# A change to a kernel

A Trainium2 kernel in raw Bass. Each change is traced through the code before it is run; then its result is given, and at the end why.

## The inputs

The reference program's inputs, by name, type and shape:

~~~text
x: float32 [32, 56, 128]
ctx_1024: float32 [32, 1500, 128]
mask_BxSxS2_if1: int32 [32, 56, 1500]
g_xattn: float32 [2]
g_ffn: float32 [2]
L0_xattn_qw: float32 [128, 128]
L0_xattn_qb: float32 [128]
L0_xattn_kw: float32 [128, 128]
L0_xattn_kb: float32 [128]
L0_xattn_vw: float32 [128, 128]
L0_xattn_vb: float32 [128]
L0_xattn_ow: float32 [128, 128]
L0_xattn_ob: float32 [128]
L0_ffn_w_ln1: float32 [128]
L0_ffn_Wq: float32 [128, 1024]
L0_ffn_Wkva: float32 [128, 48]
L0_ffn_Wkvb: float32 [16, 512]
L0_ffn_Wo: float32 [1024, 128]
L0_ffn_w_ln2: float32 [128]
L0_ffn_Wgate: float32 [128, 8]
L0_ffn_expert_bias: float32 [8]
L0_ffn_Wg: float32 [8, 128, 64]
L0_ffn_Wu: float32 [8, 128, 64]
L0_ffn_Wd: float32 [8, 64, 128]
L0_ffn_sWg: float32 [1, 128, 64]
L0_ffn_sWu: float32 [1, 128, 64]
L0_ffn_sWd: float32 [1, 64, 128]
L1_xattn_Wq: float32 [128, 128]
L1_xattn_bq: float32 [128]
L1_xattn_Wk: float32 [128, 128]
L1_xattn_bk: float32 [128]
L1_xattn_Wv: float32 [128, 128]
L1_xattn_bv: float32 [128]
L1_xattn_Wo: float32 [128, 128]
L1_xattn_bo: float32 [128]
L1_ffn_Wr: float32 [128, 8]
L1_ffn_W1: float32 [8, 128, 512]
L1_ffn_b1: float32 [8, 512]
L1_ffn_W2: float32 [8, 512, 128]
L1_ffn_b2: float32 [8, 128]
~~~

## The kernel

This version passes the check below. Parts that the changes do not touch are left out, as marked.

~~~python
from contextlib import ExitStack
import numpy as np
import concourse.bass as bass
from concourse import mybir
F32 = mybir.dt.float32
I32 = mybir.dt.int32
U32 = mybir.dt.uint32
BF16 = mybir.dt.bfloat16
ALU = mybir.AluOpType
ACT = mybir.ActivationFunctionType
AX = mybir.AxisListType
C = 128
T = 56
# ... lines 14 to 16 left out
PAIRS = H // 2
ROWS = 2 * T
KC = 125
KCH = KEYS // KC
SB = 3
SW = KEYS // SB
# ... lines 23 to 31 left out
HF = 16
NOPE = 32
ROPE = 32
RANK = 16
KD = RANK + ROPE
THETA = 100000.0
E = 8
I0 = 64
F1 = 512
FB = F1 // C
# ... lines 42 to 46 left out
    def sem(name):
        mine.append(nc.alloc_semaphore(ph + name))
        return mine[-1]
# ... lines 50 to 54 left out
def norm_phase(nc, res, src_gate, want_rms, ph):
    XT, XN, UPD = res["XT"], res["XN"], res["UPD"]
    tokens = res["tokens"]
    W, N = chunks_of(tokens)
    with ExitStack() as ctx:
        sem = phase_semaphores(nc, ctx, ph)
        sb = lambda n, s: ctx.enter_context(nc.sbuf_tensor(ph + n, s, F32))
# ... lines 62 to 81 left out
        def cols(n):
# ... lines 83 to 139 left out
        sem = phase_semaphores(nc, ctx, ph)
# ... lines 141 to 158 left out
            dve.tensor_copy(res["identb"][:, :], res["ident"][:, :]).then_inc(made, 1)
# ... lines 160 to 163 left out
def xattn_phase(nc, res, w, mask, ph):
    XN, UPD, B = res["XN"], res["UPD"], res["B"]
    tokens = res["tokens"]
    masked = mask is not None
    W, N = chunks_of(tokens)
    PARTS = SLOTS * 2 * DH
    DEPTH = PARTS + 2
    HALF = PAIRS // 2
    VD = 2 * DH + 1
    with ExitStack() as ctx:
        sem = phase_semaphores(nc, ctx, ph)
        sb = lambda n, s, d=F32: ctx.enter_context(nc.sbuf_tensor(ph + n, s, d))
        pb = lambda n, s: ctx.enter_context(nc.psum_tensor(ph + n, s, F32))
# ... lines 177 to 191 left out
        mx = sb("mx", [ROWS, PAIRS])
        mpart = sb("mpart", [ROWS, PAIRS, 2], BF16)
        pT = sb("pT", [KC, 2, KCH * ROWS])
# ... lines 195 to 236 left out
        s_done = sem("s_done")
        s_taken = sem("s_taken")
# ... lines 239 to 243 left out
        p_ready = sem("p_ready")
# ... lines 245 to 252 left out
        out_done = sem("out_done")
        out_taken = sem("out_taken")
# ... lines 255 to 328 left out
        def _(pool):
# ... lines 330 to 335 left out
            def split_keys(b):
                for u in range(SB):
                    cols = slice(u * SW, (u + 1) * SW)
# ... lines 339 to 376 left out
        def _(pe):
            def keys(b, s, u):
                pe.matmul(misc_ps[:, 0:SW], wk[:, :], ctxT[:, s, u * SW:(u + 1) * SW], start=True, stop=True).then_inc(k_done, 1)
            def taken_keys(b, u):
                pe.wait_ge(k32_ready, SB * b + u + 1)
            def values(s, u):
                for jj in range(VJ):
                    j = u * VJ + jj
                    mm = pe.matmul(misc_ps[0:KC, jj * C:(jj + 1) * C], ctxT[:, s, j * KC:(j + 1) * KC], wv[:, :], start=True, stop=True)
                mm.then_inc(v_done, 1)
            def sum_penalties(b):
                pe.wait_ge(pen0_ready, b + 1)
                for j in range(KCH):
                    mm = pe.matmul(misc_ps[:, 0:T], ones[0:KC, 0:C], pen0[:, j, :], start=(j == 0), stop=(j == KCH - 1))
                mm.then_inc(live_done, 1)
            def place_queries(b):
                if masked:
                    pe.wait_ge(qlive_ready, b + 1)
                for p in range(PAIRS):
                    for part in range(3):
                        x = qlive[:, part, :] if masked else qpart[:, part, bass.ds(b * T, T)]
                        mm = pe.matmul(misc_ps[0:PARTS, p * T:(p + 1) * T], res["qsel"][:, part, p, :], x, start=(part == 0), stop=(part == 2))
                mm.then_inc(qpack_done, 1)
            def turn_maxima(b, g):
                pe.wait_ge(mpart_ready, 2 * b + g + 1)
                for tt in range(HALF):
                    mm = pe.matmul(misc_ps[PARTS:DEPTH, tt * ROWS:(tt + 1) * ROWS], mpart[:, g * HALF + tt, :], res["identb"][0:ROWS, 0:ROWS], start=True, stop=True)
                mm.then_inc(mT_done, 1)
            def row_scores(i, s, t, first):
# ... lines 406 to 412 left out
                for k in range(SB):
                    mm = pe.matmul(score_ps[0:ROWS, k, 0:SW], qpack[0:PARTS, s, t, :, :].rearrange("x h q -> x (h q)"), kpack[0:PARTS, s, t, k * SW:(k + 1) * SW], start=True, stop=True)
                mm.then_inc(s_done, 1)
            def key_scores(b, s, t, first):
# ... lines 417 to 422 left out
                for k in range(SB):
# ... lines 424 to 426 left out
                    for jj in range(TB):
                        j = k * TB + jj
                        mm = pe.matmul(sT_ps[0:KC, k, jj * ROWS:(jj + 1) * ROWS], kpack[:, s, t, j * KC:(j + 1) * KC], qpack[:, s, t, :, :].rearrange("x h q -> x (h q)"),
                                       start=not masked, stop=(not masked or jj == TB - 1))
                mm.then_inc(t_done, 1)
            def weigh(b, s, t, first):
# ... lines 433 to 439 left out
                for j in range(KCH):
                    g = j % 4
                    mm = pe.matmul(pv_ps[32 * g:32 * g + 32, (t % HALF) * ROWS:(t % HALF + 1) * ROWS], vx[:, s, j, t, :], pT[:, t % 2, j * ROWS:(j + 1) * ROWS], start=(j < 4), stop=(j >= KCH - 4))
                mm.then_inc(pv_done, 1)
            def select(b):
                pe.wait_ge(pv_taken, 2 * b + 2)
                for t in range(PAIRS):
                    mm = pe.matmul(misc_ps[0:ROWS, t * VD:(t + 1) * VD], pv_sb[:, t // HALF, (t % HALF) * ROWS:(t % HALF + 1) * ROWS], res["groupsum"][:, :], start=True, stop=True)
                mm.then_inc(sel_done, 1)
            def turn(b):
                pe.wait_ge(onrm_ready, b + 1)
                pe.transpose(misc_ps[:, 0:ROWS], o_nrm[:, :, :].rearrange("r p d -> r (p d)"), res["ident"][0:ROWS, 0:ROWS]).then_inc(turn_done, 1)
            def project(b):
                pe.wait_ge(oT_ready, b + 1)
                pe.matmul(misc_ps[:, 0:T], wo[:, :], oT[:, 0:T], start=True, stop=False)
                pe.matmul(misc_ps[:, 0:T], wo[:, :], oT[:, T:ROWS], start=False, stop=True).then_inc(out_done, 1)
# ... lines 456 to 557 left out
        def _(act):
            def exps(b, t, first):
                n = PAIRS * b + t
                act.wait_ge(t_done, n + 1)
                if not (first and t < 2):
                    act.wait_ge(pv_done, n - 1)
                act.activation(pT[:, t % 2, :].rearrange("p (k w) -> p k w", k=SB), sT_ps[0:KC, :, 0:TB * ROWS], ACT.Exp).then_inc(p_ready, 1)
# ... lines 565 to 569 left out
            def take_values(b, s, u):
                act.wait_ge(v_done, SB * b + u + 1)
                act.activation(vx[:, s, u * VJ:(u + 1) * VJ, :, 0:2 * DH], misc_ps[0:KC, :].rearrange("k (j p d) -> k j p d", p=PAIRS, d=2 * DH), ACT.Copy).then_inc(v_ready, 1)
            def take_queries(b, s):
                act.wait_ge(qpack_done, b + 1)
                for hh in range(2):
                    act.activation(qpack[0:PARTS, s, :, hh, :], misc_ps[0:PARTS, 0:PAIRS * T].rearrange("x (p q) -> x p q", q=T), ACT.Copy, scale=res["slothead"][:, hh:hh + 1]).then_inc(qpack_ready, 1)
            def take_maxima(b, s, g):
                act.wait_ge(mT_done, 2 * b + g + 1)
                act.activation(qpack[PARTS:DEPTH, s, g * HALF:(g + 1) * HALF, :, :].rearrange("x p h q -> x (p h q)"), misc_ps[PARTS:DEPTH, 0:HALF * ROWS], ACT.Copy).then_inc(mT_ready, 1)
            def take_pv(b, half):
                act.wait_ge(pv_done, PAIRS * b + HALF * (half + 1))
                act.activation(pv_sb[:, half, :], pv_ps[:, 0:4 * ROWS], ACT.Copy).then_inc(pv_taken, 1)
            def take_turned(b):
                act.wait_ge(turn_done, b + 1)
                act.activation(oT[:, 0:T], misc_ps[:, 0:T], ACT.Identity, bias=bias[:, 3:4])
                act.activation(oT[:, T:ROWS], misc_ps[:, T:ROWS], ACT.Copy).then_inc(oT_ready, 1)
            def take_out(b):
                act.wait_ge(out_done, b + 1)
                act.activation(UPD[:, bass.ds(b * T, T)], misc_ps[:, 0:T], ACT.Identity, bias=bias[:, 2:3]).then_inc(out_taken, 1)
# ... lines 590 to 617 left out
            for n in range(N):
                cols = slice(n * W, (n + 1) * W)
                act.wait_ge(q32_ready, n + 1)
                act.activation(qpart[:, 0, cols], q32[:, cols], ACT.Copy).then_inc(q0_ready, 1)
                act.wait_ge(qrest_ready, n + 1)
                act.activation(qpart[:, 1, cols], q32[:, cols], ACT.Copy).then_inc(q1_ready, 1)
# ... lines 624 to 638 left out
        def _(dve):
            def take_scores(b, s, t):
                dve.wait_ge(s_done, PAIRS * b + t + 1)
                out3 = scratch[:, :].rearrange("r (k w) -> r k w", k=SB)
                if masked:
# ... lines 644 to 647 left out
                    dve.tensor_tensor_reduce(out3, score_ps[0:ROWS, :, 0:SW], m3, 1.0, -3.0e38, ALU.add, ALU.max, mx[:, t:t + 1]).then_inc(s_taken, 1)
                else:
                    dve.tensor_reduce(mx[:, t:t + 1], score_ps[0:ROWS, :, 0:SW], AX.XY, ALU.max).then_inc(s_taken, 1)
            def split_maxima(b, g):
                cols = slice(g * HALF, (g + 1) * HALF)
                n = 2 * b + g + 1
                dve.wait_ge(s_taken, PAIRS * b + (g + 1) * HALF)
                if masked:
                    dve.tensor_scalar(rowlive[:, :], mx[:, cols], MASKED / 2, None, ALU.is_gt).then_inc(rowlive_ready, 1)
                    dve.wait_ge(rowlive_ready, n)
                    dve.scalar_tensor_tensor(nmax[:, :], mx[:, cols], -1.0, rowlive[:, :], ALU.mult, ALU.mult).then_inc(nmax_ready, 1)
                    dve.wait_ge(nmax_ready, n)
                    dve.tensor_copy(mpart[:, cols, 0], nmax[:, :]).then_inc(nmax_step, 1)
                    dve.wait_ge(nmax_step, n)
                    dve.tensor_tensor(mpart[:, cols, 1], nmax[:, :], mpart[:, cols, 0], ALU.subtract).then_inc(mpart_ready, 1)
                else:
                    dve.tensor_scalar(mpart[:, cols, 0], mx[:, cols], -1.0, None, ALU.mult).then_inc(nmax_step, 1)
                    dve.wait_ge(nmax_step, n)
                    dve.scalar_tensor_tensor(mpart[:, cols, 1], mx[:, cols], -1.0, mpart[:, cols, 0], ALU.mult, ALU.subtract).then_inc(mpart_ready, 1)
            def split_keys(b, u, before):
                part = kpart[:, 0, u * SW:(u + 1) * SW]
                dve.wait_ge(k32_ready, SB * b + u + 1)
                if u == 0 and before is not None:
                    s, count = before
                    for half in range(2):
                        dve.wait_ge(kpack_dma[s][half], count)
                dve.tensor_copy(part, krest[:, u % 2, :]).then_inc(k0_ready, 1)
                dve.wait_ge(k0_ready, SB * b + u + 1)
                dve.tensor_tensor(krest[:, u % 2, :], krest[:, u % 2, :], part, ALU.subtract).then_inc(krest_ready, 1)
            def find_live(b):
# ... lines 678 to 682 left out
                dve.tensor_tensor(qlive[:, :, :], qpart[:, :, bass.ds(b * T, T)], live[:, :].unsqueeze(1).to_broadcast([C, 3, T]), ALU.mult).then_inc(qlive_ready, 1)
            def normalise(b):
                dve.wait_ge(sel_done, b + 1)
                sel = misc_ps[0:ROWS, 0:PAIRS * VD].rearrange("r (p d) -> r p d", d=VD)
                dve.reciprocal(rrow[:, :], sel[:, :, 2 * DH]).then_inc(recip_ready, 1)
                own = res["rowsel"][0:ROWS, :].unsqueeze(1).to_broadcast([ROWS, PAIRS, 2 * DH])
                dve.tensor_tensor(o_sel[:, :, :], sel[:, :, 0:2 * DH], own, ALU.mult).then_inc(osel_ready, 1)
                dve.wait_ge(recip_ready, b + 1)
                dve.wait_ge(osel_ready, b + 1)
                dve.tensor_tensor(o_nrm[:, :, :], o_sel[:, :, :], rrow[:, :].unsqueeze(2).to_broadcast([ROWS, PAIRS, 2 * DH]), ALU.mult).then_inc(onrm_ready, 1)
# ... lines 693 to 705 left out
            for n in range(N):
                dve.wait_ge(q_done, n + 1)
                cols = slice(n * W, (n + 1) * W)
                dve.tensor_scalar(q32[:, cols], misc_ps[:, 0:W], bias[:, 0:1], float(DH) ** -0.5, ALU.add, ALU.mult).then_inc(q32_ready, 1)
                dve.wait_ge(q0_ready, n + 1)
                dve.tensor_tensor(q32[:, cols], q32[:, cols], qpart[:, 0, cols], ALU.subtract).then_inc(qrest_ready, 1)
                dve.wait_ge(qrest_ready, n + 1)
                dve.wait_ge(q1_ready, n + 1)
                dve.tensor_tensor(qpart[:, 2, cols], q32[:, cols], qpart[:, 1, cols], ALU.subtract).then_inc(q2_ready, 1)
# ... lines 715 to 720 left out
def rms_phase(nc, res, src, dst, w, ph):
    W, N = chunks_of(res["tokens"])
    with ExitStack() as ctx:
        sem = phase_semaphores(nc, ctx, ph)
# ... lines 725 to 739 left out
        def _(act):
            for n in range(N):
                act.activation(sq[:, n, :], src[:, n * W:(n + 1) * W], ACT.Square).then_inc(sq_ready, 1)
# ... lines 743 to 746 left out
        def _(dve):
            for n in range(N):
                dve.wait_ge(sd_ready, n + 1)
                dve.reciprocal(sd[:, n, :], sd[:, n, :]).then_inc(rrms_ready, 1)
                dve.wait_ge(rrms_ready, n + 1)
                dve.scalar_tensor_tensor(dst[:, n * W:(n + 1) * W], src[:, n * W:(n + 1) * W], w, sd[:, n, :], ALU.mult, ALU.mult).then_inc(dst_ready, 1)
class Steps:
    def __init__(self, eng, sem):
        self.eng, self.sem, self.n = eng, sem, 0
    def __call__(self, ins):
        self.n += 1
        ins.then_inc(self.sem, 1)
        self.eng.wait_ge(self.sem, self.n)
# ... lines 760 to 768 left out
def moe_phase(nc, res, w, ph):
    HN, UPD = res["HN"], res["UPD"]
    tokens = res["tokens"]
    NT = tokens // ROWS
    W, N = chunks_of(tokens)
    G = E // 2 + 1
    units = [(n, q) for n in range(N) for q in range(G)]
    with ExitStack() as ctx:
        sem = phase_semaphores(nc, ctx, ph)
        sb = lambda n, s, d=F32: ctx.enter_context(nc.sbuf_tensor(ph + n, s, d))
        pb = lambda n, s: ctx.enter_context(nc.psum_tensor(ph + n, s, F32))
# ... lines 780 to 796 left out
        u_ps = pb("u_ps", [C, 2, 512])
# ... lines 798 to 820 left out
        def _(sp):
            for dst, src in weights:
                sp.dma_start(dst[tuple(slice(None) for _ in dst.shape)], src).then_inc(w_dma, 16)
        @block.tensor
        def _(pe):
            pe.wait_ge(w_dma, NW)
            for t in range(NT):
                mm = pe.matmul(r_ps[0:ROWS, t * E:(t + 1) * E], HN[:, t * ROWS:(t + 1) * ROWS], wgate[:, :], start=True, stop=True)
            mm.then_inc(logits_done, 1)
# ... lines 830 to 836 left out
            for k, (n, q) in enumerate(units):
# ... lines 838 to 842 left out
                pe.matmul(u_ps[0:m, k % 2, 0:W], wu[:, q, 0:m], x, start=True, stop=True).then_inc(g_done, 1)
                if k >= 2:
                    pe.wait_ge(hid_ready, k - 1)
                for tt in range(W // ROWS):
# ... lines 847 to 850 left out
                    mm = pe.transpose(c_ps[0:m, k % 2, tt * ROWS:(tt + 1) * ROWS], wide, res["ident"][0:ROWS, 0:ROWS])
                mm.then_inc(c_done, 1)
# ... lines 853 to 856 left out
        def _(pool):
            pool.wait_ge(comb_ready, 1)
            for t in range(NT):
                pool.tensor_copy(comb_wide[:, t, :].rearrange("r (e i) -> r e i", i=I0), comb[:, t, :].unsqueeze(2).to_broadcast([ROWS, E + 1, I0])).then_inc(wide_ready, 1)
        @block.scalar
        def _(act):
            act.wait_ge(max_off, 1)
            act.activation(probs[:, :, :], probs[:, :, :], ACT.Exp).then_inc(exp_ready, 1)
# ... lines 865 to 871 left out
        def _(dve):
# ... lines 873 to 878 left out
            dve.tensor_tensor(probs[:, :, :], probs[:, :, :], each(stat[:, :]), ALU.subtract).then_inc(max_off, 1)
            dve.wait_ge(exp_ready, 1)
            step(dve.tensor_reduce(stat[:, :], probs[:, :, :], AX.X, ALU.add))
            step(dve.reciprocal(stat[:, :], stat[:, :]))
            step(dve.tensor_tensor(probs[:, :, :], probs[:, :, :], each(stat[:, :]), ALU.mult))
            top_two(dve, step, probs[:, :, :], best[:, :, :], where[:, :, :], wheref[:, :, :], iota[:, :], one_hot[:, :, :, :])
            step(dve.tensor_tensor(stat[:, :], best[:, :, 0], best[:, :, 1], ALU.add))
            step(dve.reciprocal(stat[:, :], stat[:, :]))
            step(dve.tensor_tensor(one_hot[:, 0, :, :], one_hot[:, 0, :, :], one_hot[:, 1, :, :], ALU.add))
            step(dve.tensor_tensor(probs[:, :, :], probs[:, :, :], one_hot[:, 0, :, :], ALU.mult))
            step(dve.memset(comb[:, :, E:E + 1], 1.0))
            dve.tensor_tensor(comb[:, :, 0:E], probs[:, :, :], each(stat[:, :]), ALU.mult).then_inc(comb_ready, 1)
            def take(n):
                dve.wait_ge(y_done, (n + 1) * G)
                cols = slice(n * W, (n + 1) * W)
                dve.tensor_tensor(UPD[:, cols], UPD[:, cols], y_ps[:, 0:W], ALU.add).then_inc(y_taken, 1)
            for k, (n, q) in enumerate(units):
# ... lines 896 to 899 left out
                dve.tensor_tensor(hid[0:m, k % 2, :], sg[0:m, k % 2, :], u_ps[0:m, k % 2, 0:W], ALU.mult).then_inc(hu_ready, 1)
                dve.wait_ge(hu_ready, k + 1)
                dve.wait_ge(c_done, k + 1)
                dve.tensor_tensor(hid[0:m, k % 2, :], hid[0:m, k % 2, :], c_ps[0:m, k % 2, 0:W], ALU.mult).then_inc(hid_ready, 1)
# ... lines 904 to 906 left out
def expert_ffn_phase(nc, res, w, ph):
    XN, UPD = res["XN"], res["UPD"]
    tokens, B = res["tokens"], res["B"]
    W, N = chunks_of(tokens)
    BW = W // T
    with ExitStack() as ctx:
        sem = phase_semaphores(nc, ctx, ph)
        sb = lambda n, s, d=F32: ctx.enter_context(nc.sbuf_tensor(ph + n, s, d))
        pb = lambda n, s: ctx.enter_context(nc.psum_tensor(ph + n, s, F32))
# ... lines 916 to 928 left out
        wt = sb("wt", [B, 4])
# ... lines 930 to 947 left out
        hs_ready = sem("hs_ready")
# ... lines 949 to 955 left out
        def _(sp):
            for dst, src in small + [(w1, w["w1"]), (w2, w["w2"])]:
                sp.dma_start(dst[tuple(slice(None) for _ in dst.shape)], src).then_inc(w_dma, 16)
        def over_chunks(eng, chunk):
            chunk(0, True)
            if N > 1:
                with eng.Fori(1, N) as n:
                    chunk(n, False)
        @block.tensor
        def _(pe):
# ... lines 966 to 970 left out
            def up(n, e, first):
                x = XN[:, bass.ds(n * W, W)]
                for f in range(FB):
                    if not (first and e == 0):
                        pe.wait_ge(hs_ready, FB * (E * n + e - 1) + f + 1)
                    pe.matmul(h_ps[:, f, 0:W], w1[:, e, f * C:(f + 1) * C], x, start=True, stop=True).then_inc(h_done, 1)
            def down(n, e, first):
                pe.wait_ge(hs_ready, FB * (E * n + e) + FB)
                if not (first and e < 2):
                    pe.wait_ge(y_taken, E * n + e - 1)
                for f in range(FB):
                    mm = pe.matmul(y_ps[:, e % 2, 0:W], w2[:, e, f, :], hs[:, e % 2, f, :], start=(f == 0), stop=(f == FB - 1))
                mm.then_inc(y_done, 1)
            def chunk(n, first):
                for e in range(E):
# ... lines 986 to 988 left out
                    elif not first:
# ... lines 990 to 993 left out
        def _(act):
            act.wait_ge(diff_ready, 1)
            act.activation(wt[:, 0:1], wt[:, 0:1], ACT.Exp).then_inc(exp_ready, 1)
            act.wait_ge(w_dma, NW)
            def chunk(n, first):
                for e in range(E):
                    for f in range(FB):
# ... lines 1001 to 1003 left out
                        act.activation(hs[:, e % 2, f, :], h_ps[:, f, 0:W], ACT.Gelu, bias=b1[:, e, f:f + 1]).then_inc(hs_ready, 1)
            over_chunks(act, chunk)
        @block.vector
        def _(dve):
            step = Steps(dve, route)
            step(dve.memset(ones[:, :], 1.0))
            step(dve.memset(wt[:, :], 0.0))
            step(dve.tensor_reduce(pooled[:, :], XN[:, :].rearrange("c (b t) -> c b t", t=T), AX.X, ALU.add))
            dve.tensor_scalar(pooled[:, :], pooled[:, :], 1.0 / T, None, ALU.mult).then_inc(pooled_ready, 1)
# ... lines 1013 to 1015 left out
            top_two(dve, step, lg[:, :, :], best[:, :, :], where[:, :, :], wheref[:, :, :], iota[0:B, :], one_hot[:, :, :, :])
            dve.tensor_tensor(wt[:, 0:1], best[:, 0, 1:2], best[:, 0, 0:1], ALU.subtract).then_inc(diff_ready, 1)
            dve.wait_ge(exp_ready, 1)
            step(dve.tensor_scalar(wt[:, 1:2], wt[:, 0:1], 1.0, None, ALU.add))
            step(dve.reciprocal(wt[:, 2:3], wt[:, 1:2]))
            step(dve.tensor_tensor(wt[:, 3:4], wt[:, 0:1], wt[:, 2:3], ALU.mult))
            step(dve.tensor_scalar(comb[:, :], one_hot[:, 0, 0, :], wt[:, 2:3], None, ALU.mult))
            step(dve.scalar_tensor_tensor(comb[:, :], one_hot[:, 1, 0, :], wt[:, 3:4], comb[:, :], ALU.mult, ALU.add))
            dve.tensor_tensor(diag[:, :, :], comb[:, :].unsqueeze(2).to_broadcast([B, E, B]), res["ident"][0:B, 0:B].unsqueeze(1).to_broadcast([B, E, B]), ALU.mult).then_inc(diag_ready, 1)
            dve.wait_ge(spread, 1)
            dve.tensor_copy(cw[:, :, :], r_ps[:, 0:E * B].rearrange("c (e b) -> c e b", b=B)).then_inc(cw_ready, 1)
            dve.wait_ge(cw_ready, 1)
            def chunk(n, first):
                cols = bass.ds(n * W, W)
                for e in range(E):
                    k = E * n + e
                    dve.wait_ge(y_done, k + 1)
                    weight = cw[:, e, bass.ds(n * BW, BW)].unsqueeze(2).to_broadcast([C, BW, T])
                    y3 = y_ps[:, e % 2, 0:W].rearrange("c (b t) -> c b t", t=T)
                    dst = UPD[:, cols] if e == 0 else part[:, e % 2, :]
                    if e >= 2:
                        dve.wait_ge(added, (E - 1) * n + e - 2)
                    dve.scalar_tensor_tensor(dst.rearrange("c (b t) -> c b t", t=T), y3, b2[:, e:e + 1], weight, ALU.add, ALU.mult).then_inc(y_taken, 1)
                    dve.wait_ge(y_taken, k + 1)
                    if e:
                        if e >= 2:
                            dve.wait_ge(added, (E - 1) * n + e - 1)
                        dve.tensor_tensor(UPD[:, cols], UPD[:, cols], part[:, e % 2, :], ALU.add).then_inc(added, 1)
            over_chunks(dve, chunk)
def store_phase(nc, res, gate, out, ph):
    XT, UPD = res["XT"], res["UPD"]
    W, N = chunks_of(res["tokens"])
    with ExitStack() as ctx:
        sem = phase_semaphores(nc, ctx, ph)
        x_ready = sem("x_ready")
        stored = sem("stored")
        block = ctx.enter_context(nc.Block())
        @block.vector
        def _(dve):
            for n in range(N):
                cols = slice(n * W, (n + 1) * W)
                dve.scalar_tensor_tensor(XT[:, cols], UPD[:, cols], gate, XT[:, cols], ALU.mult, ALU.add).then_inc(x_ready, 1)
        @block.sync
        def _(sp):
            for n in range(N):
                sp.wait_ge(x_ready, n + 1)
                sp.dma_start(out[:, n * W:(n + 1) * W], XT[:, n * W:(n + 1) * W]).then_inc(stored, 16)
            sp.wait_ge(stored, 16 * N)
# ... lines 1064 to 1070 stand in the diff
        pb = lambda n, s: ctx.enter_context(nc.psum_tensor(ph + n, s, F32))
        wcos = sb("wcos", [C, PAIRS + 1, C])
        wsin = sb("wsin", [C, PAIRS + 1, C])
        wqn = sb("wqn", [2 * NOPE, PAIRS, C])
        wkvb = sb("wkvb", [2 * NOPE, PAIRS, 2 * RANK])
        wo = sb("wo", [2 * NOPE, PAIRS, C])
        wlat = sb("wlat", [C, 2 * RANK])
        tabs = sb("tabs", [C, 2, T])
        causal = sb("causal", [C, T])
        latsel = sb("latsel", [ROWS, 2 * RANK])
        wout = sb("wout", [C, 2, C])
        hs2 = sb("hs2", [C, 2, 2, 2, T])
        tc_ = sb("tc", [C, 2, 4, ROWS])
        ts_ = sb("ts", [C, 2, 4, ROWS])
        tck = sb("tck", [C, ROWS])
# ... lines 1086 to 1092 stand in the diff
        pT = sb("pT", [ROWS, 2, PAIRS * C])
        uT = sb("uT", [C, 2, 2 * ROWS])
        proj_ps = pb("proj_ps", [C, 4, 512])
        key_ps = pb("key_ps", [C, 512])
        s_ps = pb("s_ps", [C, 2, 512])
        u_ps = pb("u_ps", [C, 512])
        w_dma = sem("w_dma")
# ... lines 1100 to 1105 stand in the diff
        rot_a = sem("rot_a")
        rot_b = sem("rot_b")
        q_ready = sem("q_ready")
        rot_k = sem("rot_k")
# ... lines 1110 to 1116 stand in the diff
        sum_ready = sem("sum_ready")
        rec_ready = sem("rec_ready")
        p_ready = sem("p_ready")
        pT_done = sem("pT_done")
        pT_ready = sem("pT_ready")
        u_done = sem("u_done")
        u_ready = sem("u_ready")
        out_done = sem("out_done")
        out_taken = sem("out_taken")
        block = ctx.enter_context(nc.Block())
# ... lines 1127 to 1142 stand in the diff
                sp.dma_start(dst[tuple(slice(None) for _ in dst.shape)], src).then_inc(w_dma, 16)
        @block.gpsimd
        def _(pool):
# ... lines 1146 to 1172 stand in the diff
            for p in range(PAIRS):
                pe.matmul(key_ps[:, p * 2 * RANK:(p + 1) * 2 * RANK], wqn[:, p, :], wkvb[:, p, :], start=True, stop=True)
            for p in range(PAIRS):
                g = 32 * (p % 4)
# ... lines 1177 to 1358 stand in the diff
    ang = np.outer(np.arange(T, dtype=f32), freqs).astype(f32)
    cos, sin = np.cos(ang).T, np.sin(ang).T
    tabs = np.zeros((C, 2, T), f32)
    for base in (0, 64):
        tabs[base:base + RANK, 0] = 1.0
        tabs[base + RANK:base + KD, 0] = np.repeat(cos, 2, axis=0)
        tabs[base + RANK:base + KD:2, 1] = -sin
        tabs[base + RANK + 1:base + KD:2, 1] = sin
    causal = np.zeros((C, T), f32)
    for base in (0, 64):
        causal[base:base + T] = np.where(np.tril(np.ones((T, T), bool)), 0.0, -1.0e30)
    r = np.arange(ROWS)
    latsel = (r[:, None] // T == np.arange(2 * RANK)[None, :] // RANK).astype(f32)
    return {"tabs": tabs, "causal": causal, "latsel": latsel}
def lay_out_self_attention(Wq, Wkva, Wkvb, Wo):
    D = NOPE + ROPE
    q = Wq.reshape(C, PAIRS, 2, D)
    swap = np.arange(ROPE) ^ 1
    z = lambda *s: np.zeros(s, np.float32)
    wcos, wsin = z(C, PAIRS + 1, 2, 64), z(C, PAIRS + 1, 2, 64)
    wcos[:, :PAIRS, :, RANK:KD] = q[..., NOPE:]
    wsin[:, :PAIRS, :, RANK:KD] = q[..., NOPE:][..., swap]
    wcos[:, PAIRS, :, 0:KD] = Wkva[:, None, :]
    wsin[:, PAIRS, :, RANK:KD] = Wkva[:, None, RANK:][..., swap]
    wqn = q[..., :NOPE].transpose(2, 3, 1, 0).reshape(2 * NOPE, PAIRS, C)
    kvb = Wkvb.reshape(RANK, PAIRS, 2, NOPE)
    wkvb = z(2, NOPE, PAIRS, 2, RANK)
    for h in range(2):
        wkvb[h, :, :, h, :] = kvb[:, :, h, :].transpose(2, 1, 0)
    wo = Wo.reshape(PAIRS, 2, D, C)[:, :, :NOPE].transpose(1, 2, 0, 3).reshape(2 * NOPE, PAIRS, C)
    lat = Wkva[:, :RANK]
    c = np.ascontiguousarray
    return {"wcos": c(wcos.reshape(C, PAIRS + 1, C)), "wsin": c(wsin.reshape(C, PAIRS + 1, C)), "wqn": c(wqn), "wkvb": c(wkvb.reshape(2 * NOPE, PAIRS, 2 * RANK)),
            "wo0": c(wo), "wlat": c(np.concatenate([lat, lat], 1))}
def constants_xattn():
    c = np.arange(C)
    d = np.arange(2 * DH)
    rowsel = ((c[:, None] // T == d[None, :] // DH) & (c[:, None] < ROWS)).astype(np.float32)
    groupsum = (c[:, None] % 32 == np.arange(2 * DH + 1)[None, :]).astype(np.float32)
    x = np.arange(SLOTS * 2 * DH)
    part = np.array(Q_PART)[x // (2 * DH)]
    qsel = (part[None, None, None, :] == np.arange(3)[None, :, None, None]) & (
        c[:, None, None, None] == np.arange(PAIRS)[None, None, :, None] * 2 * DH + (x % (2 * DH))[None, None, None, :])
    slothead = (x[:, None] // DH % 2 == np.arange(2)[None, :]).astype(np.float32)
    return {"ident": np.eye(C, dtype=np.float32), "rowsel": rowsel, "groupsum": groupsum, "slothead": slothead, "qsel": qsel.astype(np.float32)}
def lay_out_experts0(Wg, Wu, Wd, sWg, sWu, sWd):
    z = np.zeros((C, I0), np.float32)
    pair = lambda a: a.reshape(E // 2, 2, C, I0).transpose(2, 0, 1, 3).reshape(C, E // 2, C)
# ... lines 1407 to 1409 left out
def build_program(nc, aps, out, B):
    tokens = B * T
    with ExitStack() as ctx:
        sb = lambda n, s: ctx.enter_context(nc.sbuf_tensor(n, s, F32))
        res = {"B": B, "tokens": tokens}
        for name, shape in (("XT", [C, tokens]), ("XN", [C, tokens]), ("UPD", [C, tokens]), ("HN", [C, tokens]), ("gates", [C, 4]), ("avg", [C, C]), ("eps", [C, 1]),
                            ("ident", [C, C]), ("slothead", [SLOTS * 2 * DH, 2]), ("rowsel", [C, 2 * DH]), ("groupsum", [C, 2 * DH + 1]), ("rmsw", [C, 2])):
            res[name] = sb(name, shape)
        res["identb"] = ctx.enter_context(nc.sbuf_tensor("identb", [C, C], BF16))
        res["qsel"] = ctx.enter_context(nc.sbuf_tensor("qsel", [C, 3, PAIRS, SLOTS * 2 * DH], BF16))
# ... lines 1420 to 1423 left out
        norm_phase(nc, res, gate(0), (res["rmsw"][:, 0:1], res["HN"]), "p3_")
        self_attention_phase(nc, res, aps, "p4_")
        rms_phase(nc, res, res["UPD"], res["HN"], res["rmsw"][:, 1:2], "p5_")
# ... lines 1427 to 1432 left out
def lay_out(a):
    c = np.ascontiguousarray
    a = {k: np.asarray(v) for k, v in a.items()}
    B = a["x"].shape[0]
# ... lines 1437 to 1460 left out
def kernel(**inputs):
# ... lines 1462 to 1464 left out
    B = arrays["ctxT"].shape[0]
# ... lines 1466 to 1471 left out
~~~

## The check

Each version is built for the chip and then run in the instruction-level simulator with its race detector on. The run must end, and the outputs must be finite and agree with the reference within bounds. A version can fail by a data race, a semaphore race, a deadlock, NaN or inf, wrong values, a read of memory that it has not written, or a refusal by the build. The simulator fills memory that was never written with NaN and refuses most reads of bytes that still belong to an earlier tile.

## Change 1, to the kernel above

~~~diff
--- before.py
+++ after.py
@@ -1064,7 +1064,6 @@
 def self_attention_phase(nc, res, w, ph):
     XN, HN, UPD = res["XN"], res["HN"], res["UPD"]
     NT = res["B"] // 2
-    Q = 2 * NOPE + 2 * ROPE
     with ExitStack() as ctx:
         sem = phase_semaphores(nc, ctx, ph)
         sb = lambda n, s, d=F32: ctx.enter_context(nc.sbuf_tensor(ph + n, s, d))
@@ -1086,7 +1085,8 @@
         tsk = sb("tsk", [C, ROWS])
         qp = sb("qp", [C, 2, PAIRS, ROWS + 8])
         kblk = sb("kblk", [C, 2, 2, ROWS])
-        latb = sb("latb", [ROWS, 3, 2, 2 * RANK])
+        causalb = sb("causalb", [C, T], BF16)
+        latb = sb("latb", [ROWS, 2, 2, 2 * RANK])
         s_sb = sb("s_sb", [C, 2, HF * T])
         mx = sb("mx", [C, 2, HF])
         rs = sb("rs", [C, 2, HF])
@@ -1100,6 +1100,7 @@
         zeroed = sem("zeroed")
         fold_done = sem("fold_done")
         folded = sem("folded")
+        causal_ready = sem("causal_ready")
         hs_ready = sem("hs_ready")
         proj_done = sem("proj_done")
         key_done = sem("key_done")
@@ -1110,7 +1111,6 @@
         lat_ready = sem("lat_ready")
         k_ready = sem("k_ready")
         s_done = sem("s_done")
-        s_taken = sem("s_taken")
         mx_ready = sem("mx_ready")
         sub_ready = sem("sub_ready")
         e_ready = sem("e_ready")
@@ -1127,16 +1127,22 @@
         weights = [(wcos, w["wcos"]), (wsin, w["wsin"]), (wqn, w["wqn"]), (wkvb, w["wkvb"]), (wo, w["wo0"]),
                    (wlat, w["wlat"]), (tabs, w["tabs"]), (causal, w["causal"]), (latsel, w["latsel"])]
         NW = 16 * len(weights)
-        def over_tiles(eng, tile):
+        def over_slots(eng, slot):
             for i in range(min(2, NT // 2)):
-                tile(i, 0)
-                tile(i, 1)
+                slot(i, 0)
+                slot(i, 1)
             if NT > 4:
                 with eng.Fori(2, NT // 2) as i:
-                    tile(i, 0)
-                    tile(i, 1)
-        def first(i):
-            return isinstance(i, int) and i == 0
+                    slot(i, 0)
+                    slot(i, 1)
+            slot(NT // 2, 0)
+            slot(NT // 2, 1)
+            slot(NT // 2 + 1, 0)
+        def exists(n):
+            return not isinstance(n, int) or 0 <= n < NT
+        def wait(eng, sem, value):
+            if not isinstance(value, int) or value > 0:
+                eng.wait_ge(sem, value)
         @block.sync
         def _(sp):
             for dst, src in weights:
@@ -1146,27 +1152,29 @@
             pool.memset(qp[:, :, :, :], 0.0).then_inc(zeroed, 1)
             pool.memset(kblk[:, :, :, :], 0.0).then_inc(zeroed, 1)
             pool.wait_ge(zeroed, 2)
-            def tile(i, s):
-                n = 2 * i + s
-                if not first(i):
-                    pool.wait_ge(key_done, n - 1)
-                src = HN[:, bass.ds(n * ROWS, ROWS)].rearrange("c (b t) -> c b t", t=T)
-                for twice in range(2):
-                    ins = pool.tensor_copy(hs2[:, s, :, twice, :], src)
-                ins.then_inc(hs_ready, 1)
-                pool.wait_ge(rot_k, 2 * n + 2)
-                if not first(i):
-                    pool.wait_ge(s_done, n - 1)
-                for b in range(2):
-                    for hh in range(2):
-                        half = slice(64 * hh, 64 * hh + 64)
-                        pool.tensor_tensor(kblk[half, s, b, hh * T:hh * T + T], tck[half, b * T:b * T + T], tsk[half, b * T:b * T + T], ALU.add).then_inc(k_ready, 1)
-                pool.wait_ge(k_ready, 4 * n + 4)
-                for half in range(2):
-                    pool.wait_ge(rot_b, 2 * n + half + 1)
-                    g = 4 * (1 - half)
-                    pool.tensor_tensor(qp[:, s, g:g + 4, 0:ROWS], tc_[:, half, :, :], ts_[:, half, :, :], ALU.add).then_inc(q_ready, 1)
-            over_tiles(pool, tile)
+            def add_queries(m, s, half):
+                pool.wait_ge(rot_b, 2 * m + half + 1)
+                g = 4 * (1 - half)
+                pool.tensor_tensor(qp[:, s, g:g + 4, 0:ROWS], tc_[:, half, :, :], ts_[:, half, :, :], ALU.add).then_inc(q_ready, 1)
+            def slot(i, s):
+                m = 2 * i + s
+                if exists(m):
+                    pool.wait_ge(rot_k, 2 * m + 2)
+                    wait(pool, s_done, m - 1)
+                    wait(pool, q_ready, 2 * m)
+                    for b in range(2):
+                        for hh in range(2):
+                            half = slice(64 * hh, 64 * hh + 64)
+                            pool.tensor_tensor(kblk[half, s, b, hh * T:hh * T + T], tck[half, b * T:b * T + T], tsk[half, b * T:b * T + T], ALU.add).then_inc(k_ready, 1)
+                    pool.wait_ge(k_ready, 4 * m + 4)
+                    add_queries(m, s, 0)
+                if exists(m - 2):
+                    s3 = s_sb[:, s, :].rearrange("q (h t) -> q h t", t=T)
+                    pool.wait_ge(rec_ready, m - 1)
+                    pool.tensor_tensor(s3, s3, rs[:, s, :].unsqueeze(2).to_broadcast([C, HF, T]), ALU.mult).then_inc(p_ready, 1)
+                if exists(m):
+                    add_queries(m, s, 1)
+            over_slots(pool, slot)
         @block.tensor
         def _(pe):
             pe.wait_ge(w_dma, NW)
@@ -1177,182 +1185,134 @@
                 mm = pe.matmul(u_ps[g:g + 32, (p // 4) * C:(p // 4 + 1) * C], wkvb[:, p, :], wo[:, p, :], start=True, stop=True)
             mm.then_inc(fold_done, 1)
             pe.wait_ge(folded, 2)
-            def turn(i, s):
-                n = 2 * i + s
-                pe.wait_ge(p_ready, n + 1)
-                for p in range(PAIRS):
-                    mm = pe.transpose(proj_ps[0:ROWS, p // 4, (p % 4) * C:(p % 4 + 1) * C], s_sb[:, s, p * ROWS:(p + 1) * ROWS], res["ident"][:, :])
-                mm.then_inc(pT_done, 1)
-            def project(i, s, turned):
-                n = 2 * i + s
-                tokens = HN[:, bass.ds(n * ROWS, ROWS)]
-                for half in range(2):
-                    if not (first(i) and s == 0):
-                        pe.wait_ge(rot_b, 2 * n - 1 + half)
-                    if half == 1 and turned is not None:
-                        pe.wait_ge(pT_ready, turned + 1)
-                    bank = 2 * (1 - half)
-                    for k, wt in enumerate((wcos, wsin)):
-                        for pp in range(4):
-                            mm = pe.matmul(proj_ps[:, bank + k, pp * ROWS:(pp + 1) * ROWS], wt[:, 4 * (1 - half) + pp, :], tokens, start=True, stop=True)
-                    mm.then_inc(proj_done, 1)
-                    if half == 0:
-                        pe.wait_ge(hs_ready, n + 1)
-                        if not (first(i) and s == 0):
-                            pe.wait_ge(lat_ready, 2 * n)
-                        for k, wt in enumerate((wcos, wsin)):
-                            pe.matmul(key_ps[:, k * ROWS:(k + 1) * ROWS], wt[:, PAIRS, :], tokens, start=True, stop=True)
-                        for b in range(2):
-                            mm = pe.matmul(key_ps[0:ROWS, 256 + b * 2 * RANK:256 + (b + 1) * 2 * RANK], hs2[:, s, b, :, :].rearrange("c a t -> c (a t)"), wlat[:, :], start=True, stop=True)
-                        mm.then_inc(key_done, 1)
-            def scores(i, s):
-                n = 2 * i + s
+            pe.wait_ge(causal_ready, 1)
+            def scores(n, s):
                 pe.wait_ge(q_ready, 2 * n + 2)
                 pe.wait_ge(k_ready, 4 * n + 4)
-                if not (first(i) and s == 0):
-                    pe.wait_ge(s_taken, n)
-                for p in range(PAIRS):
+                wait(pe, sub_ready, n)
+                for k in range(2):
+                    pe.matmul(s_ps[:, k, 0:8 * T].rearrange("q (h t) -> q h t", t=T), res["identb"][:, :], causalb[:, :].unsqueeze(1).to_broadcast([C, 8, T]), start=True, stop=False)
+                    for p in range(4 * k, 4 * k + 4):
+                        for b in range(2):
+                            mm = pe.matmul(s_ps[64 * b:64 * b + 64, k, (p % 4) * ROWS:(p % 4 + 1) * ROWS], qp[:, s, p, b * T:b * T + 64], kblk[:, s, b, :], start=False, stop=(p % 4 == 3))
+                mm.then_inc(s_done, 1)
+            def project(m, half):
+                bank = 2 * (1 - half)
+                tokens = HN[:, bass.ds(m * ROWS, ROWS)]
+                for k, wt in enumerate((wcos, wsin)):
+                    for pp in range(4):
+                        mm = pe.matmul(proj_ps[:, bank + k, pp * ROWS:(pp + 1) * ROWS], wt[:, bank * 2 + pp, :], tokens, start=True, stop=True)
+                mm.then_inc(proj_done, 1)
+            def slot(i, s):
+                m = 2 * i + s
+                if exists(m - 2):
+                    scores(m - 2, s)
+                if exists(m):
+                    wait(pe, rot_b, 2 * m - 1)
+                    project(m, 0)
+                    wait(pe, rot_k, 2 * m)
+                wait(pe, lat_ready, 2 * (m - 2))
+                if exists(m):
+                    for k, wt in enumerate((wcos, wsin)):
+                        mm = pe.matmul(key_ps[:, k * ROWS:(k + 1) * ROWS], wt[:, PAIRS, :], HN[:, bass.ds(m * ROWS, ROWS)], start=True, stop=True)
+                if exists(m - 2):
+                    pe.wait_ge(hs_ready, m - 1)
                     for b in range(2):
-                        mm = pe.matmul(s_ps[64 * b:64 * b + 64, p // 4, (p % 4) * ROWS:(p % 4 + 1) * ROWS], qp[:, s, p, b * T:b * T + 64], kblk[:, s, b, :], start=True, stop=True)
-                mm.then_inc(s_done, 1)
-            def finish(i, s, lat):
-                n = 2 * i + s
-                pe.wait_ge(pT_ready, n + 1)
-                if not (first(i) and s == 0):
-                    pe.wait_ge(out_taken, n)
-                for pg in range(2):
-                    for b in range(2):
-                        for g in range(4):
-                            p = 4 * pg + g
-                            mm = pe.matmul(u_ps[32 * g:32 * g + 32, pg * ROWS + b * T:pg * ROWS + b * T + T], latb[:, s, b, :], pT[:, s, p * C + 64 * b:p * C + 64 * b + T], start=True, stop=True)
-                mm.then_inc(u_done, 1)
-                pe.wait_ge(u_ready, n + 1)
-                for pg in range(2):
-                    mm = pe.matmul(u_ps[:, 256:256 + ROWS], wout[:, pg, :], uT[:, s, pg * ROWS:(pg + 1) * ROWS], start=(pg == 0), stop=(pg == 1))
-                mm.then_inc(out_done, 1)
-            def tile(i, s):
-                if not first(i):
-                    turn(i - 1, s)
-                project(i, s, None if first(i) else 2 * (i - 1) + s)
-                if s == 1:
-                    scores(i, 0)
-                elif not first(i):
-                    scores(i - 1, 1)
-                if not first(i):
-                    finish(i - 1, s, None)
-            over_tiles(pe, tile)
-            i = NT // 2 - 1
-            turn(i, 0)
-            scores(i, 1)
-            finish(i, 0, None)
-            turn(i, 1)
-            finish(i, 1, None)
+                        mm = pe.matmul(key_ps[0:ROWS, 256 + b * 2 * RANK:256 + (b + 1) * 2 * RANK], hs2[:, s, b, :, :].rearrange("c a t -> c (a t)"), wlat[:, :], start=True, stop=True)
+                if exists(m) or exists(m - 2):
+                    mm.then_inc(key_done, 1)
+                if exists(m):
+                    wait(pe, rot_b, 2 * m)
+                if exists(m - 3):
+                    pe.wait_ge(p_ready, m - 2)
+                    for p in range(PAIRS):
+                        mm = pe.transpose(proj_ps[0:ROWS, p // 4, (p % 4) * C:(p % 4 + 1) * C], s_sb[:, 1 - s, p * ROWS:(p + 1) * ROWS], res["ident"][:, :])
+                    mm.then_inc(pT_done, 1)
+                    pe.wait_ge(pT_ready, m - 2)
+                if exists(m):
+                    project(m, 1)
+                if exists(m - 3):
+                    pe.wait_ge(lat_ready, 2 * (m - 2))
+                    wait(pe, out_taken, m - 3)
+                    for pg in range(2):
+                        for b in range(2):
+                            for g in range(4):
+                                p = 4 * pg + g
+                                mm = pe.matmul(u_ps[32 * g:32 * g + 32, pg * ROWS + b * T:pg * ROWS + b * T + T], latb[:, 1 - s, b, :], pT[:, 1 - s, p * C + 64 * b:p * C + 64 * b + T], start=True, stop=True)
+                    mm.then_inc(u_done, 1)
+                    pe.wait_ge(u_ready, m - 2)
+                    for pg in range(2):
+                        mm = pe.matmul(u_ps[:, 256:256 + ROWS], wout[:, pg, :], uT[:, 1 - s, pg * ROWS:(pg + 1) * ROWS], start=(pg == 0), stop=(pg == 1))
+                    mm.then_inc(out_done, 1)
+            over_slots(pe, slot)
         @block.scalar
         def _(act):
-            def exps(i, s):
-                n = 2 * i + s
-                act.wait_ge(sub_ready, n + 1)
-                act.activation(s_sb[:, s, :], s_sb[:, s, :], ACT.Exp, scale=float(NOPE + ROPE) ** -0.5).then_inc(e_ready, 1)
-            def take_turned(i, s):
-                n = 2 * i + s
-                act.wait_ge(pT_done, n + 1)
-                if not first(i):
-                    act.wait_ge(u_done, n - 1)
-                act.activation(pT[:, s, :].rearrange("r (k w) -> r k w", k=2), proj_ps[0:ROWS, 0:2, :], ACT.Copy).then_inc(pT_ready, 1)
-            def take_u(i, s):
-                n = 2 * i + s
-                act.wait_ge(u_done, n + 1)
-                if not first(i):
-                    act.wait_ge(out_done, n - 1)
-                act.activation(uT[:, s, :], u_ps[:, 0:2 * ROWS], ACT.Copy).then_inc(u_ready, 1)
-            def tile(i, s):
-                if not first(i):
-                    take_turned(i - 1, s)
-                if s == 1:
-                    exps(i, 0)
-                elif not first(i):
-                    exps(i - 1, 1)
-                if not first(i):
-                    take_u(i - 1, s)
-            over_tiles(act, tile)
-            i = NT // 2 - 1
-            take_turned(i, 0)
-            exps(i, 1)
-            take_u(i, 0)
-            take_turned(i, 1)
-            take_u(i, 1)
+            def slot(i, s):
+                m = 2 * i + s
+                if exists(m - 2):
+                    act.wait_ge(sub_ready, m - 1)
+                    act.activation(s_sb[:, s, :], s_sb[:, s, :], ACT.Exp, scale=float(NOPE + ROPE) ** -0.5).then_inc(e_ready, 1)
+                if exists(m - 3):
+                    act.wait_ge(pT_done, m - 2)
+                    act.activation(pT[:, 1 - s, :].rearrange("r (k w) -> r k w", k=2), proj_ps[0:ROWS, 0:2, :], ACT.Copy).then_inc(pT_ready, 1)
+                if exists(m - 1):
+                    for b in range(2):
+                        src = HN[:, bass.ds((m - 1) * ROWS + b * T, T)]
+                        ins = act.activation(hs2[:, 1 - s, b, :, :], src.unsqueeze(1).to_broadcast([C, 2, T]), ACT.Copy)
+                    ins.then_inc(hs_ready, 1)
+                if exists(m - 3):
+                    act.wait_ge(u_done, m - 2)
+                    act.activation(uT[:, 1 - s, :], u_ps[:, 0:2 * ROWS], ACT.Copy).then_inc(u_ready, 1)
+            over_slots(act, slot)
         @block.vector
         def _(dve):
             dve.wait_ge(w_dma, NW)
+            dve.tensor_copy(causalb[:, :], causal[:, :]).then_inc(causal_ready, 1)
             dve.wait_ge(fold_done, 1)
             dve.tensor_copy(wcos[:, 0:PAIRS, :].rearrange("c p (h x) -> c p h x", h=2)[:, :, :, 0:RANK], key_ps[:, 0:PAIRS * 2 * RANK].rearrange("c (p h r) -> c p h r", h=2, r=RANK)).then_inc(folded, 1)
             dve.tensor_copy(wout[:, :, :], u_ps[:, 0:2 * C].rearrange("x (g c) -> x g c", c=C)).then_inc(folded, 1)
             def table(k, reps):
                 return tabs[:, k, :].unsqueeze(1).to_broadcast([C, reps, T])
-            def rotate(i, s, half):
-                n = 2 * i + s
-                dve.wait_ge(proj_done, 2 * n + half + 1)
-                if not (first(i) and s == 0):
-                    dve.wait_ge(q_ready, 2 * n - 1 + half)
+            def rotate(m, half):
+                dve.wait_ge(proj_done, 2 * m + half + 1)
+                wait(dve, q_ready, 2 * m - 1 + half)
                 for k, (dst, done) in enumerate(((tc_, rot_a), (ts_, rot_b))):
                     src = proj_ps[:, 2 * (1 - half) + k, 0:4 * ROWS].rearrange("c (m t) -> c m t", t=T)
                     dve.tensor_tensor(dst[:, half, :, :].rearrange("c p (b t) -> c (p b) t", t=T), src, table(k, 8), ALU.mult).then_inc(done, 1)
-            def keys(i, s):
-                n = 2 * i + s
-                dve.wait_ge(key_done, n + 1)
-                if not (first(i) and s == 0):
-                    dve.wait_ge(k_ready, 4 * n)
-                for k, dst in enumerate((tck, tsk)):
-                    src = key_ps[:, k * ROWS:(k + 1) * ROWS].rearrange("c (b t) -> c b t", t=T)
-                    dve.tensor_tensor(dst[:, :].rearrange("c (b t) -> c b t", t=T), src, table(k, 2), ALU.mult).then_inc(rot_k, 1)
-                if not first(i):
-                    dve.wait_ge(u_done, n - 1)
-                for b in range(2):
-                    dve.tensor_tensor(latb[:, s, b, :], key_ps[0:ROWS, 256 + b * 2 * RANK:256 + (b + 1) * 2 * RANK], latsel[:, :], ALU.mult).then_inc(lat_ready, 1)
-            def softmax_front(i, s):
-                n = 2 * i + s
+            def slot(i, s):
+                m = 2 * i + s
                 s3 = s_sb[:, s, :].rearrange("q (h t) -> q h t", t=T)
-                dve.wait_ge(s_done, n + 1)
-                if not first(i):
-                    dve.wait_ge(pT_done, n - 1)
-                dve.tensor_tensor(s_sb[:, s, :].rearrange("q (k h t) -> q k h t", k=2, t=T), s_ps[:, :, 0:4 * ROWS].rearrange("q k (h t) -> q k h t", t=T),
-                                  causal[:, :].unsqueeze(1).unsqueeze(1).to_broadcast([C, 2, 8, T]), ALU.add).then_inc(s_taken, 1)
-                dve.wait_ge(s_taken, n + 1)
-                dve.tensor_reduce(mx[:, s, :], s3, AX.X, ALU.max).then_inc(mx_ready, 1)
-                dve.wait_ge(mx_ready, n + 1)
-                dve.tensor_tensor(s3, s3, mx[:, s, :].unsqueeze(2).to_broadcast([C, HF, T]), ALU.subtract).then_inc(sub_ready, 1)
-            def softmax_back(i, s):
-                n = 2 * i + s
-                s3 = s_sb[:, s, :].rearrange("q (h t) -> q h t", t=T)
-                dve.wait_ge(e_ready, n + 1)
-                dve.tensor_reduce(rs[:, s, :], s3, AX.X, ALU.add).then_inc(sum_ready, 1)
-                dve.wait_ge(sum_ready, n + 1)
-                dve.reciprocal(rs[:, s, :], rs[:, s, :]).then_inc(rec_ready, 1)
-                dve.wait_ge(rec_ready, n + 1)
-                dve.tensor_tensor(s3, s3, rs[:, s, :].unsqueeze(2).to_broadcast([C, HF, T]), ALU.mult).then_inc(p_ready, 1)
-            def take_out(i, s):
-                n = 2 * i + s
-                dve.wait_ge(out_done, n + 1)
-                cols = bass.ds(n * ROWS, ROWS)
-                dve.tensor_tensor(UPD[:, cols], u_ps[:, 256:256 + ROWS], XN[:, cols], ALU.add).then_inc(out_taken, 1)
-            def tile(i, s):
-                rotate(i, s, 0)
-                keys(i, s)
-                rotate(i, s, 1)
-                if s == 1:
-                    softmax_front(i, 0)
-                    softmax_back(i, 0)
-                elif not first(i):
-                    softmax_front(i - 1, 1)
-                    softmax_back(i - 1, 1)
-                if not first(i):
-                    take_out(i - 1, s)
-            over_tiles(dve, tile)
-            i = NT // 2 - 1
-            softmax_front(i, 1)
-            softmax_back(i, 1)
-            take_out(i, 0)
-            take_out(i, 1)
+                if exists(m - 2):
+                    dve.wait_ge(s_done, m - 1)
+                    dve.tensor_reduce(mx[:, s, :].rearrange("q (k h) -> q k h", k=2), s_ps[:, :, 0:4 * ROWS].rearrange("q k (h t) -> q k h t", t=T), AX.X, ALU.max).then_inc(mx_ready, 1)
+                    wait(dve, pT_done, m - 3)
+                    dve.wait_ge(mx_ready, m - 1)
+                    dve.tensor_tensor(s_sb[:, s, :].rearrange("q (k h t) -> q k h t", k=2, t=T), s_ps[:, :, 0:4 * ROWS].rearrange("q k (h t) -> q k h t", t=T),
+                                      mx[:, s, :].rearrange("q (k h) -> q k h", k=2).unsqueeze(3).to_broadcast([C, 2, 8, T]), ALU.subtract).then_inc(sub_ready, 1)
+                if exists(m):
+                    rotate(m, 0)
+                if exists(m) or exists(m - 2):
+                    dve.wait_ge(key_done, m + 1)
+                if exists(m):
+                    wait(dve, k_ready, 4 * m)
+                    for k, dst in enumerate((tck, tsk)):
+                        src = key_ps[:, k * ROWS:(k + 1) * ROWS].rearrange("c (b t) -> c b t", t=T)
+                        dve.tensor_tensor(dst[:, :].rearrange("c (b t) -> c b t", t=T), src, table(k, 2), ALU.mult).then_inc(rot_k, 1)
+                if exists(m - 2):
+                    wait(dve, u_done, m - 3)
+                    for b in range(2):
+                        dve.tensor_tensor(latb[:, s, b, :], key_ps[0:ROWS, 256 + b * 2 * RANK:256 + (b + 1) * 2 * RANK], latsel[:, :], ALU.mult).then_inc(lat_ready, 1)
+                    dve.wait_ge(e_ready, m - 1)
+                    dve.tensor_reduce(rs[:, s, :], s3, AX.X, ALU.add).then_inc(sum_ready, 1)
+                    dve.wait_ge(sum_ready, m - 1)
+                    dve.reciprocal(rs[:, s, :], rs[:, s, :]).then_inc(rec_ready, 1)
+                if exists(m):
+                    rotate(m, 1)
+                if exists(m - 3):
+                    dve.wait_ge(out_done, m - 2)
+                    cols = bass.ds((m - 3) * ROWS, ROWS)
+                    dve.tensor_tensor(UPD[:, cols], u_ps[:, 256:256 + ROWS], XN[:, cols], ALU.add).then_inc(out_taken, 1)
+            over_slots(dve, slot)
 def constants_self_attention():
     f32 = np.float32
     freqs = (f32(1.0) / f32(THETA) ** (np.arange(0, ROPE * 1, 2, dtype=f32) / f32(ROPE))).astype(f32)
~~~

### Trace

1. The diff in order, no judgement:
   - `Q` is removed. `causalb` (bf16, [C, T]) is new, and `latb` shrinks from 3 to 2 slots.
   - `causal_ready` is added and `s_taken` removed.
   - `over_tiles` and `first` become `over_slots`, `exists` and `wait`. There are three extra slots after the loop.
   - Pool loses the `hs2` copies and gains the product with `rs`.
   - PE is rebuilt. The mask is added by matmul in `s_ps`, the latents come two slots late, and transposes go to `proj_ps` banks 0 and 1.
   - ACT gains `hs2` and runs exp, `pT` and `uT` per slot.
   - DVE reads `s_ps` twice (max, subtract) and has a new order.

2. Slot range. With NT = 8, `over_slots` gives m = 0..3, then the loop m = 4..7, then m = 8, 9, 10. Tile m is projected in slot m, scored in slot m+2 and finished in slot m+3, so tile 7 ends in slot 10. Inside the loop `exists` is always true and m-3 >= 1. The range closes.

3. Is the mask matmul legal and accumulated? `identb` is bf16 [C, C], made by a printed `tensor_copy` in an earlier phase. `causalb` is written by DVE after `w_dma`, and PE does `pe.wait_ge(causal_ready, 1)`. The first matmul has `start=True` over 448 columns of bank k on 128 partitions. The score matmuls then use `start=False` on partitions 64b..64b+63. The Trainium skill's PSUM page says a start clears the bits of the bank on the quadrants it writes and sets those of its columns, so the later matmuls add. Banks k = 0 and 1 are separate. The sums are right.

4. `s_ps` reuse. `wait(pe, sub_ready, n)` holds scores(n) until tile n-1 has been subtracted. The max is ordered before the subtract by `mx_ready`. Closed.

5. `hs2` now comes from ACT. Slot j writes tile j-1 into slot 1-s. The earlier user, tile j-3, is read by PE in slot j-1. ACT has already waited for `pT_done` >= j-2, set in PE slot j after those reads, and the TensorE page says matmuls complete in program order. PE's `hs_ready` m-1 covers tile m-2. Closed.

6. Two-slot buffers.
   - `latb`: DVE waits for `u_done` m-3, that is tile m-4, the previous owner.
   - `s_sb`: `pT_done` m-3 covers tile m-4, and with it Pool's read of `rs`.
   - `pT`: ACT's `u_done` wait of the slot before covers tile m-5 by queue order.
   - `qp` and `kblk`: Pool waits for `s_done` m-1, tile m-2.
   - `uT` and `u_ps`: covered by `u_done`, `u_ready` and `out_taken` m-3.

7. Can the slots deadlock? Take m = 5.
   - PE scores(3) needs `q_ready` 8, from the end of Pool slot 4, which needs `rot_b` 10 from the end of DVE slot 4.
   - DVE slot 5 needs `s_done` 4, then `proj_done` 11, then `key_done` 6. PE gives all three before it waits for `p_ready` 3, which Pool gives in slot 4.
   - DVE's `e_ready` 4 needs only ACT's exp. `rotate(5, 1)` needs `proj_done` 12, after `pT_ready` 3 from ACT slot 5.
   - Pool's product needs `rec_ready` 4, set before that rotate.

   No cycle. `key_done` rises once in each of slots 0..NT+1, matching `m + 1`.

8. `proj_ps` banks in a steady slot. `project(m, 0)` fills banks 2 and 3 after `rot_b` 2m-1. Banks 0 and 1 are next written by the transposes of tile m-3, after `wait(pe, rot_b, 2 * m)`, which says `rotate(m-1, 1)` has read them. `project(m, 1)` then waits for `pT_ready` m-2. All guarded while tile m exists.

9. What happens at m = NT? The guard is `if exists(m): wait(pe, rot_b, 2 * m)`, so slot NT skips it, yet `if exists(m - 3)` still transposes tile NT-3 into `proj_ps[0:ROWS, p // 4, ...]`, banks 0 and 1. With NT = 8, those banks last held `project(7, 1)`, read by `rotate(7, 1)` at the end of DVE slot 7. Does another wait order that read before the transposes?
   - scores(6): `q_ready` 14 ends with tile 6 and needs `rot_b` 14. `k_ready` 28 is tile 6. `sub_ready` 6 is set at the start of DVE slot 7.
   - `lat_ready` 12 is tile 5, in DVE slot 7 before `rotate(7, 1)`.
   - `hs_ready` 7 is ACT slot 7, which depends on nothing later.
   - `p_ready` 6 is tile 5's product, in Pool slot 7 after `add_queries(7, s, 0)`. That gives `rot_b` 15 (half 0). Its `rec_ready` 6 is also set before `rotate(7, 1)` on DVE.
   - `rot_b` 16 is waited for only by Pool's `add_queries(7, s, 1)`, which comes after the product.

   None covers the last two DVE reads.

10. The two sides are therefore PE writes to banks 0 and 1, and DVE `tensor_tensor` reads of the same banks and partitions, with no order between them. The old tail was safe: tile NT-2's softmax came after `rotate(i, 1, 1)` on DVE, so its `p_ready` implied the read. The new order puts `rec_ready` ahead of the rotate and loses that. The PSUM page warns that a TensorE write against a VectorE read on one bank and quadrant is a collision, and no wait excludes it here.

11. Does the fault need a certain NT? For any even NT >= 4, slot NT has tile NT-3. For NT = 2 that transpose is absent, but slot 2 then writes latents into `key_ps` with `rot_k` skipped and `lat_ready` at value 0, beside the DVE reads for tile 1 in the same bank. Either size leaves an unordered pair.

12. Remaining tail. For NT >= 4, the `key_ps` write in slot NT is covered by `lat_ready` 2(NT-2), set after the `rot_k` reads of DVE slot NT-1. At m = NT+1, `p_ready` NT-1 follows `add_queries(NT-1, s, 1)` on Pool, hence `rot_b` 2NT. Only slot NT is bare.

13. Weighing. Operands, counts and buffers hold, and no deadlock appears. On a typical schedule Pool's long product probably lets the rotate finish first, so values may come out right. A detector that follows semaphores should still see an unordered PSUM pair in slot NT, as no printed wait joins them. The forecast is a data race on `proj_ps` banks 0 and 1.

Verdict before the run: it fails with a data race (chance of passing: 10 in 100).

### Result

The version failed with a data race.

~~~text
PsumBankConflict: PSUM bank conflict (core 0): PE WRITE(p4_proj_ps) and the earlier DVE READ(p4_proj_ps) both use PSUM bank 0, partitions 0-31, and nothing orders them: the earlier instruction is DVE instruction #1622 and engine PE is only synchronized with DVE instructions through #1621.
Prior Instruction I-4913 : DVE TensorTensor wait:S[p4_q_ready]>=R[DVE_tmp_4884] out=[dt.float32@p4_tc_set+448:[[896, 128], [1, 448]]] in=[dt.float32@p4_proj_ps_set:[[2048, 128], [1, 448]], dt.float32@p4_tabs_set:[[112, 128], [0, 8], [1, 56]]] op=AluOpType.mult  update:S[p4_rot_a]++1
Current Instruction I-4541 :  PE Matmult wait:S[p4_p_ready]>=14 out=[dt.float32@p4_proj_ps_set:[[2048, 112], [1, 128]]] in=[dt.float32@ident_set:[[128, 128], [1, 128]], dt.float32@p4_s_sb_set+896:[[1792, 128], [1, 112]]] start_tensor_calc=True stop_tensor_calc=True is_transpose=True tile_size=(128, 128) tile_position=(0, 0) 
~~~

## Trying a fix

Step 9 found this. `p_ready` >= 14 is m-2, so m = NT = 16; `p4_tc_set+448` is half 1, `rotate(15, 1)`, against the transposes into bank 0. PE needs `rot_b` 2 * NT there. The `rot_k` guard from step 11 has the same slip.

~~~diff
--- before.py
+++ after.py
@@ -1211,4 +1211,5 @@
                     wait(pe, rot_b, 2 * m - 1)
                     project(m, 0)
+                if exists(m - 1):
                     wait(pe, rot_k, 2 * m)
                 wait(pe, lat_ready, 2 * (m - 2))
@@ -1222,5 +1223,5 @@
                 if exists(m) or exists(m - 2):
                     mm.then_inc(key_done, 1)
-                if exists(m):
+                if exists(m - 1):
                     wait(pe, rot_b, 2 * m)
                 if exists(m - 3):
~~~

In slot NT the transposes now wait for `rot_b` 2 * NT, the last `rotate`, and the latents for `rot_k` 2 * NT. Both counts are reached in DVE slot NT-1, which needs only PE work issued before, so no cycle arises. Slot NT+1 skips both waits, whose counts would never come. Earlier slots are unchanged. The remaining risk is a second fault that the first one hid. Chance of passing: 87 in 100.

The patched version passed the check.

The run confirms that `rot_b` 2 * NT before the slot-NT transposes closes the race and that the new guards hang nothing at NT = 16; the patched version was not run on a chip. It cures the fault and takes back nothing of the change. The `rot_k` hunk matters only at NT = 2, since `lat_ready` already orders the larger sizes; no run tested it alone.

## Why change 1 failed

Rule, from message and code: a PE write and a DVE read of one bank and partition quadrant need a semaphore path between them. Before the change, `softmax_back(i, 0)` came after `rotate(i, s, 1)` on DVE, so `p_ready` covered the read. The PSUM page says such an overlap raises `PSUM_COLLISION` and spoils reads, so on a chip the run can end with an error and wrong data if the two overlap in time.

The trace in hindsight. Steps 9 and 10 decided it, and the message confirms the same pair at NT = 16.

Step 7 has a false count: "`q_ready` 8, from the end of Pool slot 4, which needs `rot_b` 10 from the end of DVE slot 4". Tile 3 gives `q_ready` 8 at the end of Pool slot 3, needing `rot_b` 8 from DVE slot 3. The absence of a cycle stands.

Step 13's "Pool's long product probably lets the rotate finish first" is a timing guess; not run. Step 3 leans on the order of phases, whose calls are partly left out.

The NT = 2 pair on `key_ps` in step 11 follows from the printed waits. The patched version orders it with `rot_k` 4 before the latents of slot 2; that size was not run. The pass at the tested size supports the rest of the tail.

To carry over. When a pipeline's drain slots put a wait under one existence guard and the write it protects under another, check every slot where the write runs without the wait, and follow each remaining semaphore back to the last read of that memory (in PSUM, of that bank and quadrant), especially if the reader engine's order changed.
